# A change to a kernel

A Trainium2 kernel in raw Bass. Each change is traced through the code before it is run; then its result is given, and at the end why.

## The inputs

From the reference program:

~~~python
kernel_name = 'mk_prb_d1_jaxref_r4_321df6'
_drawn_inputs = setup_inputs
def setup_inputs(seed: int=0):
    np.random.seed(seed)
    _w = jnp.asarray
    def _L0_attn_setup():
        import jax, jax.numpy as jnp
        import numpy as np
        NUM_HEADS = 16
        ROPE_BASE = 10000.0
        def _rotate_half(x):
            half = x.shape[-1] // 2
            x1, x2 = (x[..., :half], x[..., half:])
            return jnp.concatenate((-x2, x1), axis=-1)
        def _rope_cos_sin(seq_len, dim, dtype):
            inv_freq = 1.0 / ROPE_BASE ** (jnp.arange(0, dim, 2, dtype=jnp.float32) / dim)
            t = jnp.arange(seq_len, dtype=jnp.float32)
            freqs = jnp.einsum('i,j->ij', t, inv_freq)
            emb = jnp.concatenate((freqs, freqs), axis=-1)
            return (emb.astype(dtype), None)
        key = jax.random.key(seed)
        k1, k2, k3 = jax.random.split(key, 3)
        B, S, D = (4, 256, 512)
        return {'hidden_states': jax.random.normal(k1, (B, S, D), dtype=jnp.float32), 'w_qkv': jax.random.normal(k2, (3 * D, D), dtype=jnp.float32) * 0.02, 'b_qkv': jax.random.normal(k3, (3 * D,), dtype=jnp.float32) * 0.02}
    _L0_attn_in = _L0_attn_setup()
    def _L0_ffn_setup():
        import jax, jax.numpy as jnp
        import numpy as np
        GROUP_SIZE = 64
        def ternary_quant(w_fp32, g=GROUP_SIZE):
            w = w_fp32.astype(jnp.bfloat16)
            w_g = w.reshape(-1, g)
            scale = jnp.clip(jnp.mean(jnp.abs(w_g), axis=-1, keepdims=True), 1e-08, None)
            q = jnp.clip(jnp.round(w_g / scale), -1, 1)
            w_hat = (q * scale).reshape(w.shape)
            return w + jax.lax.stop_gradient(w_hat - w)
        def rms_norm(x):
            eps = jnp.finfo(x.dtype).eps.astype(jnp.float32)
            xf = x.astype(jnp.float32)
            inv = jax.lax.rsqrt(jnp.mean(xf * xf, axis=-1, keepdims=True) + eps)
            return (xf * inv).astype(x.dtype)
        key = jax.random.key(seed)
        k1, k2, k3 = jax.random.split(key, 3)
        B, S, D = (2, 512, 512)
        H = 4 * D
        x = jax.random.normal(k1, (B, S, D), dtype=jnp.float32).astype(jnp.bfloat16)
        w_gate_up = jax.random.normal(k2, (2 * H, D), dtype=jnp.float32) * 0.02
        w_proj = jax.random.normal(k3, (D, H), dtype=jnp.float32) * 0.02
        return {'x': x, 'w_gate_up': w_gate_up, 'w_proj': w_proj}
    _L0_ffn_in = _L0_ffn_setup()
    _d = {'L0_attn_hidden_states': _L0_attn_in['hidden_states'], 'L0_attn_w_qkv': _L0_attn_in['w_qkv'], 'L0_attn_b_qkv': _L0_attn_in['b_qkv'], 'L0_ffn_w_gate_up': _L0_ffn_in['w_gate_up'], 'L0_ffn_w_proj': _L0_ffn_in['w_proj']}
    _x0 = _d['L0_attn_hidden_states']
    _d['L0_attn_hidden_states'] = jax.random.normal(jax.random.fold_in(jax.random.key(seed), 1), (1, 4096, 512), dtype=_x0.dtype)
    del _x0
    return _d
def setup_inputs(seed=0):
    import zlib
    import numpy as np
    out = dict(_drawn_inputs(seed))
    spreads = {}
    factors = {'L0_attn_w_qkv': 2.983, 'L0_attn_b_qkv': 3.284}
    for name, (base, spread) in spreads.items():
        noise = np.random.default_rng([zlib.crc32(name.encode()), seed]).standard_normal(out[name].shape)
        drawn = base * np.exp(spread * noise) if base else spread * noise
        out[name] = jnp.asarray(drawn.astype(out[name].dtype))
    for name, factor in factors.items():
        out[name] = (out[name] * factor).astype(out[name].dtype)
    return out
~~~

## The kernel

This version passes the check below. Parts that the changes do not touch are left out, as marked.

~~~python
import itertools
from contextlib import ExitStack
import numpy as np
import concourse.bass as bass
from concourse import mybir
ALU = mybir.AluOpType
ACT = mybir.ActivationFunctionType
AX = mybir.AxisListType
F32 = mybir.dt.float32
F32R = mybir.dt.float32r
BF16 = mybir.dt.bfloat16
P = 128
T = 4096
D = 512
HEADS = 16
HD = D // HEADS
HID = 4 * D
G = 512
NG = T // G
TPG = G // P
NT = T // P
KT = D // P
HT = HID // P
QKT = 2 * D // P
QUANT = 2 * HID * KT * P // P + HT * D
QC = QUANT // G
QPG = QC // NG
QGROUP = 64
GU_COLS = 2 * HT * KT * P
DMA = 16
MASKED = -1.0e30
SCALE = 1.0 / float(np.sqrt(np.float32(HD)))
LN_EPS = 1e-5
RMS_EPS = float(np.finfo(np.float32).eps)
ROT = [(i + HD // 2) % HD for i in range(HD)]
def declare(nc):
    dram = lambda name, shape, dt: nc.dram_tensor(name, shape, dt, kind="Internal").ap()
    return dict(
        xn=dram("xn_split", [NG, 2, P, KT, G], F32),
        wt=dram("w_ternary", [NG, P, QPG * G], F32),
        qk=dram("qk_split", [2, 2, HEADS // 8, 2, P, T], F32),
        v=dram("v_tokens", [NT, P, D], F32),
        y=dram("y_heads", [HEADS, P, NT, HD], F32),
    )
class Own:
    def __init__(self, eng, sem, start=0):
        self.eng, self.sem, self.start, self.n = eng, sem, start, 0
    def step(self, ins):
        self.later(ins)
        self.wait()
    def later(self, ins):
        self.n += 1
        ins.then_inc(self.sem, 1)
    def wait(self):
        self.eng.wait_ge(self.sem, self.start + self.n)
def constants(nc, ctx, K):
    sb = lambda name, shape, dt: ctx.enter_context(nc.sbuf_tensor(name, shape, dt))
    K["ident"] = sb("ident", [P, P], F32)
    K["identr"] = sb("identr", [P, P], F32R)
    K["mask_q"] = sb("mask_q", [P, P], F32R)
# ... lines 61 to 64 left out
    K["const_step"] = ctx.enter_context(nc.semaphore("const_step"))
    K["const_ready"] = ctx.enter_context(nc.semaphore("const_ready"))
    dblock = ExitStack()
    with dblock:
        draft = lambda name: dblock.enter_context(nc.sbuf_tensor(name, [P, P], F32))
# ... lines 70 to 72 left out
        def _(pool):
            own = Own(pool, K["const_step"])
            own.step(pool.memset(K["ident"][:, :], 0.0))
            own.step(pool.memset(upper[:, :], 0.0))
            own.step(pool.memset(lower[:, :], 0.0))
            own.step(pool.memset(K["fold"][:, :], 0.0))
            own.step(pool.memset(K["block1"][:, :], 0.0))
            own.step(pool.memset(K["block1"][0:QGROUP, 0:QGROUP], 1.0))
            own.step(pool.memset(K["block1"][QGROUP:P, QGROUP:P], 1.0))
            own.step(pool.memset(K["ones_hd"][:, :], 1.0))
            own.step(pool.affine_select(out=K["ident"][:, :], in_=K["ident"][:, :], compare_op=ALU.not_equal,
                                        fill=1.0, base=0, pattern=[[-1, P]], channel_multiplier=1))
            own.step(pool.affine_select(out=upper[:, :], in_=upper[:, :], compare_op=ALU.is_ge,
                                        fill=MASKED, base=0, pattern=[[-1, P]], channel_multiplier=1))
            own.step(pool.affine_select(out=lower[:, :], in_=lower[:, :], compare_op=ALU.is_ge,
                                        fill=MASKED, base=0, pattern=[[1, P]], channel_multiplier=-1))
            for to, frm in ((K["identr"], K["ident"]), (K["mask_q"], upper), (K["mask_k"], lower)):
                own.step(pool.tensor_copy(to[:, :], frm[:, :]))
            for a in range(P // HD):
                own.step(pool.affine_select(out=K["fold"][:, :], in_=K["fold"][:, :],
                                            compare_op=ALU.not_equal, fill=1.0, base=-HD * a,
                                            pattern=[[-1, HD]], channel_multiplier=1))
def project(nc, K, S, x, w_qkv, b_qk, b_v, rope, w_mlp):
    cols = QPG * G
    WQ_CHUNKS = KT * 3 * D // cols
    SLOTS = TPG + QKT
    PJ = 4
    EB = 4
    CHUNK_AT = {0: 0, 1: 1, 3: 2, 5: 3, 7: 4, 9: 5}
    STATS_AT, ROOT_AT, APPLY_AT = 4, 5, 8
    BIAS = (16 + 1) * DMA
    assert WQ_CHUNKS <= 2 and QPG % 3 == 0 and sorted(CHUNK_AT.values()) == list(range(QPG))
    ctx = ExitStack()
    with ctx:
        sb = lambda name, shape, dt: ctx.enter_context(nc.sbuf_tensor(name, shape, dt))
        ps = lambda name, shape, dt: ctx.enter_context(nc.psum_tensor(name, shape, dt))
        sem = lambda name: ctx.enter_context(nc.semaphore(name))
# ... lines 110 to 172 left out
        KC = KT // WQ_CHUNKS
# ... lines 174 to 182 left out
        def half_rows(w, k, e):
            at = D * (e % 2) + P * (e // 2)
            return w[:, k, at:at + P]
        @block.sync
        def _(sp):
            sp.dma_start(xg[0][:, :, :], x[0]).then_inc(x_loaded[0], DMA)
            for c in range(WQ_CHUNKS):
                sp.dma_start(wq[c][:, :], w_qkv[:, c * cols:(c + 1) * cols]).then_inc(wqkv_loaded[c], DMA)
            sp.dma_start(bv[:, :], b_v.broadcast_to([P, D])).then_inc(bias_loaded, DMA)
            for ab in range(2):
                for c in range(2):
                    for hh in range(4):
                        to, frm = 64 * c + 16 * hh, 32 * hh + 16 * (hh % 2 ^ ab)
                        sp.dma_start(bqk[to:to + 16, ab:QKT:2], b_qk[frm:frm + 16, c:QKT:2],
                                     allow_slow_non_contiguous=True).then_inc(bias_loaded, DMA)
            sp.dma_start(cs[0][:, :, :], rope[0]).then_inc(cs_loaded[0], DMA)
            sp.wait_ge(wqkv_split, WQ_CHUNKS)
            sp.dma_start(wq[0][:, :], w_mlp[0]).then_inc(wq_loaded[0], DMA)
            for g in range(NG):
                b = g % 2
                if g + 1 < NG:
                    if g >= 1:
                        sp.wait_ge(wa_ready, QPG * g)
                    sp.dma_start(wq[1 - b][:, :], w_mlp[g + 1]).then_inc(wq_loaded[1 - b], DMA)
                    if g >= 1:
                        sp.wait_ge(tr_ready, TPG * g)
                    sp.dma_start(xg[1 - b][:, :, :], x[g + 1]).then_inc(x_loaded[1 - b], DMA)
                    if g >= 1:
                        sp.wait_ge(e_read, QKT * g)
                    sp.dma_start(cs[1 - b][:, :, :], rope[g + 1]).then_inc(cs_loaded[1 - b], DMA)
                for t in range(TPG):
                    sp.wait_ge(v_read, TPG * g + t + 1)
                    sp.dma_start(S["v"][TPG * g + t], vt[t][:, :]).then_inc(v_stored[t], DMA)
                sp.wait_ge(xlo_ready, TPG * (g + 1))
                sp.dma_start(S["xn"][g, 0], x_hi[b][:, :, :].bitcast(F32)).then_inc(xn_stored[b], DMA)
                sp.dma_start(S["xn"][g, 1], x_lo[b][:, :, :].bitcast(F32)).then_inc(xn_stored[b], DMA)
                for e in range(QKT):
                    qk, o, ab = e // 4, e // 2 % 2, e % 2
                    sp.wait_ge(elo_ready, QKT * g + e + 1)
                    for part, src in ((0, e_hi), (1, e_lo)):
                        dst = S["qk"][qk, part, o, ab]
                        sp.dma_start(dst[:, g * G:(g + 1) * G], src[e % EB][:, :].bitcast(F32)).then_inc(e_stored[e % EB], DMA)
                sp.wait_ge(wqo_ready, QPG * (g + 1))
                sp.dma_start(S["wt"][g], wqo[:, :].bitcast(F32)).then_inc(wqo_stored, DMA)
            for s in v_stored:
                sp.wait_ge(s, NG * DMA)
            for s in xn_stored:
                sp.wait_ge(s, NG * DMA)
            for s in e_stored:
                sp.wait_ge(s, 2 * NG * QKT // EB * DMA)
            sp.wait_ge(wqo_stored, NG * DMA)
# ... lines 234 to 404 left out
        def _(act):
            def x_high(g, t):
                act.wait_ge(tr_ready, TPG * g + t + 1)
                act.activation(x_hi[g % 2][:, :, t * P:(t + 1) * P], tr[t % 2][:, :, :], ACT.Copy).then_inc(xhi_ready, 1)
            def rows_hi(g, e):
                n = QKT * g + e
                act.wait_ge(er_ready, n + 1)
                if n >= EB:
                    act.wait_ge(e_stored[e % EB], 2 * (n // EB) * DMA)
                    act.wait_ge(elo_ready, n - EB + 1)
                act.activation(e_hi[e % EB][:, :], er[e % EB][:, :], ACT.Copy).then_inc(ehi_ready, 1)
            def widen(g, k):
                if k == 0 and g >= 1:
                    act.wait_ge(wqo_stored, g * DMA)
                act.wait_ge(wo_ready, QPG * g + k + 1)
                act.activation(wqo[:, k * G:(k + 1) * G], wo[k % 3][:, :], ACT.Copy).then_inc(wqo_ready, 1)
            act.wait_ge(var_ready, 1)
            act.activation(sd[:, :], ve[:, :], ACT.Sqrt).then_inc(sd_ready, 1)
# ... lines 423 to 470 left out
        def _(pe):
# ... lines 472 to 478 left out
            def transposes(g, t):
# ... lines 480 to 483 left out
                for k in range(KT):
                    last = pe.transpose(tr[t % 2][:, k, :], xg[g % 2][:, t, k * P:(k + 1) * P], K["ident"][:, :])
                last.then_inc(tr_ready, 1)
            def v_tile(g, t):
# ... lines 488 to 498 left out
                last.then_inc(v_ready, 1)
            def rows(g, e):
                b = g % 2
                bank_free(SLOTS * g + TPG + e - PJ)
                out = pj[(TPG + e) % PJ][:, :]
                for k in range(KT):
                    pe.matmul(out, half_rows(w_hi, k, e), x_hi[b][:, k, :], start=(k == 0), stop=False)
                    pe.matmul(out, half_rows(w_hi, k, e), x_lo[b][:, k, :], start=False, stop=False)
                    last = pe.matmul(out, half_rows(w_lo, k, e), x_hi[b][:, k, :], start=False, stop=(k == KT - 1))
                last.then_inc(e_ready, 1)
            for t in range(2):
                transposes(0, t)
            for g in range(NG):
                for s in range(SLOTS):
# ... lines 513 to 516 left out
                    else:
                        if s == SLOTS - 1 and g + 1 < NG:
                            for t in range(2):
                                transposes(g + 1, t)
                        rows(g, s - TPG)
                    if s in CHUNK_AT:
                        k = CHUNK_AT[s]
                        n = QPG * g + k
                        pe.wait_ge(wa_ready, n + 1)
                        if n >= 2:
                            pe.wait_ge(wm_ready, n - 1)
                        pe.matmul(qs[k % 2][:, :], K["block1"][:, :], wa[k % 3][:, :], start=True,
                                  stop=True).then_inc(qsum_ready, 1)
def mlp(nc, K, S, x):
    ctx = ExitStack()
    with ctx:
        sb = lambda name, shape, dt: ctx.enter_context(nc.sbuf_tensor(name, shape, dt))
        ps = lambda name, shape, dt: ctx.enter_context(nc.psum_tensor(name, shape, dt))
        sem = lambda name: ctx.enter_context(nc.semaphore(name))
# ... lines 536 to 572 left out
        def _(sp):
            for s in y_stored:
                sp.sem_inc(s, DMA)
            sp.dma_start(x_hi[:, :, :].bitcast(F32), S["xn"][0, 0]).then_inc(xn_loaded, DMA)
            sp.dma_start(x_lo[:, :, :].bitcast(F32), S["xn"][0, 1]).then_inc(xn_loaded, DMA)
            sp.dma_start(wt[:, 0:KT * P].bitcast(F32), S["wt"][0][:, 0:KT * P]).then_inc(gate_loaded, DMA)
            sp.dma_start(wt[:, KT * P:cols].bitcast(F32), S["wt"][0][:, KT * P:]).then_inc(wt_loaded[0], DMA)
            for c in range(1, NG):
                sp.dma_start(wt[:, c * cols:(c + 1) * cols].bitcast(F32), S["wt"][c]).then_inc(wt_loaded[c], DMA)
            with sp.Fori(0, NG) as g:
                sp.wait_ge(y_ready, TPG * g + 2)
                sp.dma_start(xr[:, :, :], x[g]).then_inc(xr_loaded, DMA)
                sp.wait_ge(gu_ready, 2 * HT * (g + 1))
                nxt = (g + 1) % NG
                sp.dma_start(x_hi[:, :, :].bitcast(F32), S["xn"][nxt, 0]).then_inc(xn_loaded, DMA)
                sp.dma_start(x_lo[:, :, :].bitcast(F32), S["xn"][nxt, 1]).then_inc(xn_loaded, DMA)
                for t in range(TPG):
                    sp.wait_ge(y_ready, TPG * g + t + 3)
                    sp.dma_start(S["y"][:, :, TPG * g + t, :].rearrange("h p d -> p h d"),
                                 yt[t % 2][:, :].rearrange("p (h d) -> p h d", d=HD)).then_inc(y_stored[t % 2], DMA)
            for b in range(2):
                sp.wait_ge(y_stored[b], (1 + NT // 2) * DMA)
            sp.wait_ge(xn_loaded, 2 * (NG + 1) * DMA)
        @block.tensor
        def _(pe):
            pe.sem_inc(ss_ready, 1)
            def group(g, first):
                for j in range(HT):
                    for u in range(2):
                        at = (2 * j + u) * KT * P
                        if j == 0 and u == 0:
                            pe.wait_ge(xn_loaded, 2 * DMA * (g + 1))
                        if first and at == 0:
                            pe.wait_ge(gate_loaded, DMA)
                        elif first and (at == KT * P or at % cols < KT * P):
                            pe.wait_ge(wt_loaded[(at + KT * P - 1) // cols], DMA)
                        pe.wait_ge(hf_ready, HT * g + j + 1)
                        out = gu[2 * (j % 2) + u][:, :]
                        for k in range(KT):
                            w = wt[:, at + k * P:at + (k + 1) * P]
                            pe.matmul(out, w, x_hi[:, k, :], start=(k == 0), stop=False)
                            last = pe.matmul(out, w, x_lo[:, k, :], start=False, stop=(k == KT - 1))
                        last.then_inc(gu_ready, 1)
                for t in range(TPG):
                    tok = slice(t * P, (t + 1) * P)
                    pe.wait_ge(y_ready, TPG * g + t + 1)
                    for j in range(HT):
                        at = GU_COLS + j * D
                        if first and t == 0 and (j == 0 or at % cols < D):
                            pe.wait_ge(wt_loaded[at // cols], DMA)
                        if t == 0:
                            pe.wait_ge(hl_ready, HT * g + j + 3)
                        w = wt[:, at:at + D]
                        pe.matmul(pr[t % 2][:, :], h_hi[:, j, tok], w, start=(j == 0), stop=False)
                        last = pe.matmul(pr[t % 2][:, :], h_lo[:, j, tok], w, start=False, stop=(j == HT - 1))
                    last.then_inc(pr_ready, 1)
                    if t == 0:
                        pe.wait_ge(sqa_step, HT * (g + 1) + 2)
                        for s in range(TPG):
                            last = pe.matmul(pss[:, s:s + 1], sqa[:, s * P:(s + 1) * P], K["ones_hd"][:, 0:1],
                                             start=True, stop=True)
                        last.then_inc(ss_ready, 1)
            group(0, True)
            with pe.Fori(1, NG) as g:
                group(g, False)
        @block.scalar
        def _(act):
            act.sem_inc(sq_ready, 2)
            with act.Fori(0, NG) as g:
                for j in range(HT + 1):
                    if j < HT:
                        act.wait_ge(gu_ready, 2 * (HT * g + j) + 1)
                        act.wait_ge(hf_ready, HT * g + j + 1)
                        act.activation(sg[j % 2][:, :], gu[2 * (j % 2)][:, :], ACT.Silu).then_inc(silu_ready, 1)
                    if j >= 1:
                        act.wait_ge(hf_ready, HT * g + j + 2)
                        act.activation(h_hi[:, j - 1, :], hf[(j - 1) % 2][:, :], ACT.Copy).then_inc(hh_ready, 1)
                        act.wait_ge(sqa_step, HT * g + j)
                        act.activation(sq[(j - 1) % 2][:, :], hf[(j - 1) % 2][:, :],
                                       ACT.Square).then_inc(sq_ready, 1)
                act.wait_ge(ms_ready, g + 1)
                act.activation(sd[:, :], ms[:, :], ACT.Sqrt).then_inc(msd_ready, 1)
        @block.gpsimd
        def _(pool):
            pool.sem_inc(sqa_step, 2)
            with pool.Fori(0, NG) as g:
                for j in range(HT):
                    pool.wait_ge(sq_ready, HT * g + j + 3)
                    if j == 0:
                        pool.wait_ge(ss_ready, g + 1)
                        pool.sem_inc(gate, 1)
                        pool.tensor_copy(sqa[:, :], sq[0][:, :]).then_inc(sqa_step, 1)
                    else:
                        pool.wait_ge(sqa_step, HT * g + j + 2)
                        pool.tensor_tensor(sqa[:, :], sqa[:, :], sq[j % 2][:, :], ALU.add).then_inc(sqa_step, 1)
        DVE_STEPS = 5
        @block.vector
        def _(dve):
            dve.sem_inc(hf_ready, 2)
            dve.sem_inc(hl_ready, 2)
            dve.sem_inc(y_ready, 2)
            with dve.Fori(0, NG) as g:
                own = Own(dve, dve_step, DVE_STEPS * g)
                for j in range(HT + 1):
                    if j < HT:
                        dve.wait_ge(silu_ready, HT * g + j + 1)
                        dve.wait_ge(gu_ready, 2 * (HT * g + j) + 2)
                        dve.wait_ge(sq_ready, HT * g + j + 1)
                        dve.wait_ge(hl_ready, HT * g + j + 1)
                        dve.tensor_tensor(hf[j % 2][:, :], sg[j % 2][:, :], gu[2 * (j % 2) + 1][:, :],
                                          ALU.mult).then_inc(hf_ready, 1)
                    if j >= 1:
                        dve.wait_ge(hh_ready, HT * g + j)
                        dve.tensor_tensor(h_lo[:, j - 1, :], hf[(j - 1) % 2][:, :], h_hi[:, j - 1, :].bitcast(F32),
                                          ALU.subtract).then_inc(hl_ready, 1)
                dve.wait_ge(ss_ready, g + 2)
                dve.tensor_scalar(ms[:, :], pss[:, :], 1.0 / HID, RMS_EPS, ALU.mult, ALU.add).then_inc(ms_ready, 1)
                dve.wait_ge(msd_ready, g + 1)
                own.step(dve.reciprocal(r1[:, :], sd[:, :]))
                own.step(dve.tensor_tensor(r2[:, :], r1[:, :], ms[:, :], ALU.mult))
                own.step(dve.scalar_tensor_tensor(out=r3[:, :], in0=r2[:, :], scalar=1.0, in1=sd[:, :],
                                                  op0=ALU.mult, op1=ALU.add))
                own.step(dve.tensor_scalar(r1[:, :], r3[:, :], 0.5, None, ALU.mult))
                own.step(dve.reciprocal(inv[:, :], r1[:, :]))
                dve.wait_ge(xr_loaded, DMA * (g + 1))
                for t in range(TPG):
                    dve.wait_ge(pr_ready, TPG * g + t + 1)
                    dve.wait_ge(y_stored[t % 2], (TPG // 2 * g + t // 2 + 1) * DMA)
                    dve.scalar_tensor_tensor(out=yt[t % 2][:, :], in0=pr[t % 2][:, :], scalar=inv[:, t:t + 1],
                                             in1=xr[:, t, :], op0=ALU.mult, op1=ALU.add).then_inc(y_ready, 1)
def attend(nc, K, S, out):
    ORDER = (7, 6, 1, 0, 5, 2, 4, 3)
    SUMMED = (4, 5, 6, 7)
    QUADS = NG * (NG + 1) // 2
    RUN = HEADS * QUADS
    MAXES = TPG * QUADS
    LEAD = 14
    AHEAD = LEAD * TPG
    RING = 10
    GROUPS = 4
    BANKS = 3
    FOLD_LAG = 3
    ROWS = 3 * HD
    MROWS = 2
    LOADS = 13 * DMA
    quads = [(h, k, g, q) for h in range(HEADS) for k, g in enumerate(ORDER) for q in range(g + 1)]
    chunks = [(h, k, g, t, c) for h in range(HEADS) for k, g in enumerate(ORDER) for t in range(TPG)
              for c in range(g + 1)]
    ends = {chunks.index((h, k, g, TPG - 1, g)): NG * h + k for h in range(HEADS) for k, g in enumerate(ORDER)}
    begins = [quads.index((h, k, g, 0)) for h in range(HEADS) for k, g in enumerate(ORDER)]
    def diagonal(n):
        return quads[n][3] == quads[n][2]
    def pooled(n):
        _, _, g, q = quads[n]
        return q < (g - 1 if g in SUMMED else g)
    values_by = [0]
    adds_by = [0]
    for n in range(RUN):
        values_by.append(values_by[-1] + (not diagonal(n)))
        adds_by.append(adds_by[-1] + pooled(n))
    copied_by = [0]
    for h in range(HEADS):
        for g in ORDER:
            copied_by.append(copied_by[-1] + (g > 0))
    def freed(n):
        kk = NG * quads[n][0] + quads[n][1]
        return 0 if pooled(n) else kk + 1
    def coming(n):
        return [p for p in range(AHEAD + TPG * n, AHEAD + TPG * (n + 1)) if p < len(chunks)]
    ended = {}
    for n in range(RUN):
        for p in coming(n):
            if p in ends:
                ended[n] = ends[p]
    ahead_groups = sum(at < AHEAD for at in ends)
    fold_after, turn_in = {}, {}
    for n in range(RUN - 1):
        if diagonal(n):
            at = max([n + FOLD_LAG] + [f + 2 for f in fold_after])
            if at + 2 < RUN:
                fold_after[at], turn_in[at + 1] = n, n
    tail = [n for n in range(RUN) if diagonal(n) and n not in fold_after.values()]
    def together(n):
        _, _, g, q = quads[n]
        if q == g or (q % 2 == 0 and q < g - 1):
            return []
        return [n - 1, n] if q % 2 else [n]
    def group(n):
        return NG * quads[n][0] + quads[n][1]
    rows_at, limit = {}, RUN
    for n in sorted(ended, reverse=True):
        at = min(limit - 1, begins[ended[n]] - 3)
        while at in fold_after or at in turn_in or at - 1 in turn_in:
            at -= 1
        assert at >= n + 2
        rows_at[at], limit = ended[n], at
    ctx = ExitStack()
    with ctx:
        sb = lambda name, shape, dt: ctx.enter_context(nc.sbuf_tensor(name, shape, dt))
        ps = lambda name, shape, dt: ctx.enter_context(nc.psum_tensor(name, shape, dt))
        sem = lambda name: ctx.enter_context(nc.semaphore(name))
        kst = [sb(f"kst{b}", [P, T], F32R) for b in range(2)]
        qst = [sb(f"qst{b}", [P, T], F32R) for b in range(2)]
        vh = [sb(f"vh{b}", [P, NT, HD], F32) for b in range(2)]
        yh = [sb(f"yh{b}", [P, NT, HD], F32) for b in range(2)]
        pt = [sb(f"p{b}", [P, TPG, G], F32) for b in range(RING)]
        pmax = [sb(f"pmax{b}", [P, TPG, NG], F32) for b in range(2)]
        gmax = [sb(f"gmax{b}", [P, TPG], F32) for b in range(GROUPS)]
        nm = [sb(f"nm{b}", [P, TPG, MROWS], F32R) for b in range(GROUPS)]
        acc = [sb(f"acc{b}", [P, 2, G], F32) for b in range(GROUPS)]
        ot = [sb(f"ot{b}", [P, G], F32) for b in range(GROUPS)]
        folds = sb("folds", [P, 2 * P], F32)
        rec = sb("rec", [P, TPG], F32)
        st = [ps(f"st{b}", [P, G], F32) for b in range(BANKS)]
        mx = [ps(f"mx{b}", [P, G], F32) for b in range(BANKS)]
        pv = ps("pv", [P, G], F32)
        misc = ps("misc", [P, G], F32)
        num, den = misc[:, 0:P], misc[:, P:2 * P]
        turned = misc[:, 2 * P:].rearrange("p (k n) -> p k n", k=2)
        ones_set = sem("ones_set")
        qkv_loaded = [sem(f"qkv_loaded{b}") for b in range(2)]
        y_loaded = [sem(f"y_loaded{b}") for b in range(2)]
        out_stored = [sem(f"out_stored{b}") for b in range(2)]
        mx_ready, mx_read = sem("mx_ready"), sem("mx_read")
        gmax_ready = sem("gmax_ready")
        nm_ready, nmt_ready, qrow_ready = sem("nm_ready"), sem("nmt_ready"), sem("qrow_ready")
        st_ready, p_ready = sem("st_ready"), sem("p_ready")
        pv_done = sem("pv_done")
        sum_done = sem("sum_done")
        o_copied = sem("o_copied")
        fold_done = sem("fold_done")
        fold_read = sem("fold_read")
        folded_ready = sem("folded_ready")
        turn_done = sem("turn_done")
        out_ready = sem("out_ready")
        dve_step, pool_step = sem("a_dve_step"), sem("a_pool_step")
        pool_gate = sem("pool_gate")
        block = ctx.enter_context(nc.Block())
        def width(n, j):
            return slice(j * P if diagonal(n) else 0, G)
        @block.sync
        def _(sp):
            out_v = out.rearrange("(t p) (h d) -> h p t d", p=P, d=HD)
            for h in range(HEADS):
                b = h % 2
                if h >= 2:
                    sp.wait_ge(fold_done, NG * (h - 1))
                block = slice(HD // 2 * (h % 8), HD // 2 * (h % 8 + 1))
                for ab in range(2):
                    at = HD // 2 * ab
                    for rows, part in ((0, 0), (1, 0), (2, 1)):
                        to = slice(rows * HD + at, rows * HD + at + HD // 2)
                        sp.dma_start(qst[b][to, :].bitcast(F32), S["qk"][0, part, h // 8, ab, block, :]).then_inc(qkv_loaded[b], DMA)
                    for rows, part in ((0, 0), (1, 1), (2, 0)):
                        to = slice(rows * HD + at, rows * HD + at + HD // 2)
                        sp.dma_start(kst[b][to, :].bitcast(F32), S["qk"][1, part, h // 8, ab, block, :]).then_inc(qkv_loaded[b], DMA)
                sp.dma_start(vh[b][:, :, :], S["v"][:, :, h * HD:(h + 1) * HD].rearrange("n p d -> p n d")).then_inc(qkv_loaded[b], DMA)
                if h >= 2:
                    sp.wait_ge(out_ready, h - 1)
                    sp.dma_start(out_v[h - 2], yh[b][:, :, :]).then_inc(out_stored[b], DMA)
                    sp.wait_ge(out_stored[b], h // 2 * DMA)
                sp.dma_start(yh[b][:, :, :], S["y"][h]).then_inc(y_loaded[b], DMA)
            for h in (HEADS - 2, HEADS - 1):
                sp.wait_ge(out_ready, h + 1)
                sp.dma_start(out_v[h], yh[h % 2][:, :, :]).then_inc(out_stored[h % 2], DMA)
            for b in range(2):
                sp.wait_ge(out_stored[b], HEADS // 2 * DMA)
        @block.tensor
        def _(pe):
            def max_chunk(p):
                h, _, g, t, kc = chunks[p]
                b = h % 2
                q = slice(g * G + t * P, g * G + (t + 1) * P)
                w = (t + 1) * P if kc == g else G
                if p % MAXES == 0:
                    pe.wait_ge(qkv_loaded[b], LOADS * (1 + h // 2))
                if p >= BANKS:
                    pe.wait_ge(mx_read, p - BANKS + 1)
                last = pe.matmul(mx[p % BANKS][:, 0:w], qst[b][0:ROWS, q], kst[b][0:ROWS, kc * G:kc * G + w],
                                 start=True, stop=kc < g)
                if kc == g:
                    last = pe.matmul(mx[p % BANKS][:, w - P:w], K["identr"][:, :], K["mask_q"][:, :],
                                     start=False, stop=True)
                last.then_inc(mx_ready, 1)
            def turn_maxima(kk):
                pe.wait_ge(nm_ready, kk + 1)
                for t in range(TPG):
                    last = pe.transpose(misc[0:MROWS, t * P:(t + 1) * P], nm[kk % GROUPS][:, t, :].bitcast(F32),
                                        K["ident"][:, :])
                last.then_inc(nmt_ready, 1)
            def scores(n, j):
                h, _, g, q = quads[n]
                m, b = TPG * n + j, h % 2
                if j == 0 and q == 0:
                    pe.wait_ge(qrow_ready, group(n) + 1)
                if m >= BANKS:
                    pe.wait_ge(p_ready, m - BANKS + 1)
                kb, w, bank = TPG * q + j, width(n, j), st[m % BANKS]
                last = pe.matmul(bank[:, w], kst[b][0:ROWS + MROWS, kb * P:(kb + 1) * P],
                                 qst[b][0:ROWS + MROWS, g * G + w.start:(g + 1) * G], start=True, stop=q < g)
                if q == g:
                    last = pe.matmul(bank[:, w.start:w.start + P], K["identr"][:, :], K["mask_k"][:, :],
                                     start=False, stop=True)
                last.then_inc(st_ready, 1)
            def values(n):
                h, _, g, q = quads[n]
                pe.wait_ge(p_ready, TPG * (n + 1))
                if q == 0 and copied_by[group(n)] > 0:
                    pe.wait_ge(o_copied, copied_by[group(n)])
                for j in range(TPG):
                    last = pe.matmul(pv[j * HD:(j + 1) * HD, :], vh[h % 2][:, TPG * q + j, :], pt[n % RING][:, j, :],
                                     start=(q == 0), stop=(q == g - 1), skip_group_check=True)
                last.then_inc(pv_done, 1)
            def fold_group(n):
                h, _, g, _ = quads[n]
                kk, p = group(n), pt[n % RING]
                pe.wait_ge(p_ready, TPG * (n + 1))
                if g > 0:
                    pe.wait_ge(o_copied, copied_by[kk + 1])
                    for t in range(TPG):
                        pe.matmul(num[t * HD:(t + 1) * HD, :], K["fold"][:, :], ot[kk % GROUPS][:, t * P:(t + 1) * P],
                                  start=True, stop=False, skip_group_check=True)
                for s in range(TPG + 1):
                    for c in range(TPG):
                        tile = slice(c * HD, (c + 1) * HD)
                        if s <= c:
                            j, t = s, c
                            last = pe.matmul(num[tile, :], vh[h % 2][:, TPG * g + j, :], p[:, j, t * P:(t + 1) * P],
                                             start=(g == 0 and j == 0), stop=(j == t), skip_group_check=True)
                        else:
                            j, t = s - c - 1, TPG - 1 - c
                            last = pe.matmul(den[tile, :], K["ones_hd"][:, :], p[:, j, t * P:(t + 1) * P],
                                             start=(j == 0), stop=(g == 0 and j == t), skip_group_check=True)
                if g in SUMMED:
                    for j in range(TPG):
                        for c in range(TPG):
                            t = TPG - 1 - c
                            pe.matmul(den[c * HD:(c + 1) * HD, :], K["ones_hd"][:, :],
                                      pt[(n - 1) % RING][:, j, t * P:(t + 1) * P], start=False, stop=False,
                                      skip_group_check=True)
                if g > 0:
                    pe.wait_ge(sum_done, adds_by[n])
                    for half in range(2):
                        for c in range(TPG):
                            t = TPG - 1 - c
                            last = pe.matmul(den[c * HD:(c + 1) * HD, :], K["ones_hd"][:, :],
                                             acc[kk % GROUPS][:, half, t * P:(t + 1) * P], start=False,
                                             stop=(half == 1), skip_group_check=True)
                last.then_inc(fold_done, 1)
            def turn_group(n):
                pe.wait_ge(folded_ready, group(n) + 1)
                for k in range(2):
                    last = pe.transpose(turned[:, k, :], folds[:, k * P:(k + 1) * P], K["ident"][:, :])
                last.then_inc(turn_done, 1)
            pe.wait_ge(ones_set, 2)
            waiting = []
            for p in range(AHEAD):
                max_chunk(p)
                if p in ends:
                    waiting.append((p + BANKS + 1, ends[p]))
                if waiting and (p == waiting[0][0] or p == AHEAD - 1):
                    kk = waiting.pop(0)[1]
                    if kk >= 1:
                        pe.wait_ge(qrow_ready, kk)
                    turn_maxima(kk)
            assert not waiting
            for j in range(TPG):
                scores(0, j)
            rows_free, folds_free = ahead_groups, 0
            for n in range(RUN):
                ahead = coming(n)
                for j in range(TPG):
                    if n + 1 < RUN:
                        scores(n + 1, j)
                    if j < len(ahead):
                        max_chunk(ahead[j])
                if n in rows_at:
                    pe.wait_ge(qrow_ready, rows_free)
                    if folds_free > 0:
                        pe.wait_ge(fold_read, folds_free)
                    turn_maxima(rows_at[n])
                    rows_free = rows_at[n] + 1
                if n in turn_in:
                    turn_group(turn_in[n])
                for m in together(n):
                    values(m)
                if n in fold_after:
                    pe.wait_ge(qrow_ready, rows_free)
                    if folds_free > 0:
                        pe.wait_ge(fold_read, folds_free)
                    fold_group(fold_after[n])
                    folds_free = group(fold_after[n]) + 1
            for n in tail:
                pe.wait_ge(fold_read, folds_free)
                fold_group(n)
                turn_group(n)
                folds_free = group(n) + 1
        @block.scalar
        def _(act):
            def rows(kk):
                b, g = kk // NG % 2, ORDER[kk % NG]
                act.wait_ge(nmt_ready, kk + 1)
                act.activation(qst[b][ROWS:ROWS + MROWS, g * G:(g + 1) * G], misc[0:MROWS, :], ACT.Copy).then_inc(qrow_ready, 1)
            def exps(n, blocks):
                old = n - RING
                for j in blocks:
                    act.wait_ge(st_ready, TPG * n + j + 1)
                    if j == 0 and old >= 0:
                        if freed(old) > 0:
                            act.wait_ge(fold_done, freed(old))
                        else:
                            act.wait_ge(pv_done, values_by[old + 1])
                            act.wait_ge(sum_done, adds_by[old + 1])
                    w = width(n, j)
                    act.activation(pt[n % RING][:, j, w], st[(TPG * n + j) % BANKS][:, w], ACT.Exp,
                                   scale=SCALE).then_inc(p_ready, 1)
            def copy_products(n):
                kk = group(n)
                act.wait_ge(pv_done, values_by[n + 1])
                if kk >= GROUPS:
                    act.wait_ge(fold_done, kk - GROUPS + 1)
                act.activation(ot[kk % GROUPS][:, :], pv[:, :], ACT.Copy).then_inc(o_copied, 1)
            def unload_fold(n):
                kk = group(n)
                act.wait_ge(fold_done, kk + 1)
                if kk >= 1:
                    act.wait_ge(turn_done, kk)
                act.activation(folds[:, :], misc[:, 0:2 * P], ACT.Copy).then_inc(folded_ready, 1)
            for kk in range(ahead_groups):
                rows(kk)
            exps(0, range(TPG))
            for n in range(RUN):
                if n + 1 < RUN:
                    exps(n + 1, range(0, 2))
                if n in turn_in:
                    unload_fold(turn_in[n])
                if n >= 1 and diagonal(n) and quads[n][2] > 0:
                    copy_products(n - 1)
                if n + 1 < RUN:
                    exps(n + 1, range(2, TPG))
                if n in rows_at:
                    rows(rows_at[n])
            for n in tail:
                unload_fold(n)
        @block.vector
        def _(dve):
            own = Own(dve, dve_step)
            def max_chunk(p):
                _, k, g, t, kc = chunks[p]
                w = (t + 1) * P if kc == g else G
                dve.wait_ge(mx_ready, p + 1)
                dve.reduce_max(pmax[k % 2][:, t, kc:kc + 1], mx[p % BANKS][:, 0:w], axis=AX.X).then_inc(mx_read, 1)
            def group_max(p):
                kk = ends[p]
                g = ORDER[kk % NG]
                dve.wait_ge(mx_read, p + 1)
                if kk >= GROUPS:
                    dve.wait_ge(nm_ready, kk - GROUPS + 1)
                dve.tensor_reduce(gmax[kk % GROUPS][:, :], pmax[kk % 2][:, :, 0:g + 1], axis=AX.X, op=ALU.max,
                                  negate=True).then_inc(gmax_ready, 1)
            def add_output(n, step):
                h, k, g, _ = quads[n]
                kk = group(n)
                products, totals = (turned[:, s, :].rearrange("p (t d) -> p t d", d=HD) for s in range(2))
                if step == 0:
                    dve.wait_ge(turn_done, kk + 1)
                    own.later(dve.reciprocal(rec[:, :], totals[:, :, 0]))
                    return
                if step == 1:
                    own.wait()
                    if k == 0:
                        dve.wait_ge(y_loaded[h % 2], DMA * (h // 2 + 1))
                for t in (2 * step - 2, 2 * step - 1):
                    y = yh[h % 2][:, TPG * g + t, :]
                    last = dve.scalar_tensor_tensor(out=y, in0=products[:, t, :], scalar=rec[:, TPG - 1 - t:TPG - t],
                                                    in1=y, op0=ALU.mult, op1=ALU.add)
                if step == 2:
                    last.then_inc(fold_read, 1)
                    if k == NG - 1:
                        dve.wait_ge(fold_read, kk + 1)
                        dve.sem_inc(out_ready, 1)
            for p in range(AHEAD):
                max_chunk(p)
                if p - 1 in ends:
                    group_max(p - 1)
            for n in range(RUN):
                ahead = coming(n)
                for j in range(TPG):
                    if j < len(ahead):
                        max_chunk(ahead[j])
                        if ahead[j] - 1 in ends:
                            group_max(ahead[j] - 1)
                    if j < 3 and n - 1 in turn_in:
                        add_output(turn_in[n - 1], j)
                if not ahead and len(chunks) - 1 in coming(n - 1):
                    group_max(len(chunks) - 1)
            for n in tail:
                for step in range(3):
                    add_output(n, step)
        @block.gpsimd
        def _(pool):
            for b in range(2):
                pool.memset(kst[b][ROWS:ROWS + MROWS, :].bitcast(F32), 1.0).then_inc(ones_set, 1)
            own = Own(pool, pool_step)
            def add(out, a, b):
                own.step(pool.tensor_tensor(out, a, b, ALU.add))
            def negate(kk):
                parts, m = nm[kk % GROUPS], gmax[kk % GROUPS]
                pool.wait_ge(gmax_ready, kk + 1)
                if kk >= GROUPS:
                    pool.wait_ge(nmt_ready, kk - GROUPS + 1)
                pool.sem_inc(pool_gate, 1)
                own.step(pool.tensor_copy(parts[:, :, 0], m[:, :]))
                pool.tensor_tensor(parts[:, :, 1], m[:, :], parts[:, :, 0].bitcast(F32),
                                   ALU.subtract).then_inc(nm_ready, 1)
            for kk in range(ahead_groups):
                negate(kk)
            for n in range(RUN):
                if n - 1 in ended:
                    negate(ended[n - 1])
                if not pooled(n):
                    continue
                _, _, g, q = quads[n]
                kk = group(n)
                e, a = pt[n % RING], acc[kk % GROUPS]
                if q == 0:
                    pool.wait_ge(p_ready, TPG * n + 4)
                    if kk >= GROUPS:
                        pool.wait_ge(fold_done, kk - GROUPS + 1)
                    add(a[:, :, :], e[:, 0:2, :], e[:, 2:4, :])
                else:
                    pool.wait_ge(p_ready, TPG * n + 2)
                    add(a[:, :, :], a[:, :, :], e[:, 0:2, :])
                    pool.wait_ge(p_ready, TPG * n + 4)
                    add(a[:, :, :], a[:, :, :], e[:, 2:4, :])
                pool.sem_inc(sum_done, 1)
def _rope_tables():
# ... lines 1110 to 1114 left out
    rows = np.tile(both, (1, 1, P // HD))
    return np.ascontiguousarray(rows.reshape(2, NG, G, P).transpose(1, 3, 0, 2)).astype(np.float32)
def build(nc, x, w_qkv, b_qk, b_v, w_mlp, rope, out):
    S = declare(nc)
    K = {}
# ... lines 1120 to 1126 left out
def kernel(L0_attn_hidden_states, L0_attn_w_qkv, L0_attn_b_qkv, L0_ffn_w_gate_up, L0_ffn_w_proj):
    import concourse.bacc as _bacc
    from concourse.bass_utils import run_bass_kernel_spmd as _run
    x = np.ascontiguousarray(np.asarray(L0_attn_hidden_states).reshape(T, D))
    w = np.asarray(L0_attn_w_qkv).reshape(HEADS, 3, HD, KT, P).transpose(4, 3, 1, 0, 2)
    w_qkv = np.ascontiguousarray(w.reshape(P, KT * 3 * D))
    b = np.asarray(L0_attn_b_qkv).reshape(HEADS, 3, HD).transpose(1, 0, 2)
    b_qk = np.ascontiguousarray(b[:2].reshape(QKT, P).T)
    b_v = np.ascontiguousarray(b[2].reshape(1, D))
# ... lines 1136 to 1140 left out
    args = [nc.dram_tensor(n, a.shape, mybir.dt.from_np(a.dtype), kind="ExternalInput").ap() for n, a in arrays.items()]
    out = nc.dram_tensor("out", (T, D), F32, kind="ExternalOutput").ap()
# ... lines 1143 to 1146 left out
~~~

## The check

Each version is built for the chip and then run in the instruction-level simulator with its race detector on. The run must end, and the outputs must be finite and agree with the reference within bounds. A version can fail by a data race, a semaphore race, a deadlock, NaN or inf, wrong values, a read of memory that it has not written, or a refusal by the build. The simulator fills memory that was never written with NaN and refuses most reads of bytes that still belong to an earlier tile.

## Change 1, to the kernel above

~~~diff
--- before.py
+++ after.py
@@ -28,6 +28,7 @@
 QGROUP = 64
 GU_COLS = 2 * HT * KT * P
 DMA = 16
+MROWS = 2
 MASKED = -1.0e30
 SCALE = 1.0 / float(np.sqrt(np.float32(HD)))
 LN_EPS = 1e-5
@@ -41,6 +42,7 @@
         qk=dram("qk_split", [2, 2, HEADS // 8, 2, P, T], F32),
         v=dram("v_tokens", [NT, P, D], F32),
         y=dram("y_heads", [HEADS, P, NT, HD], F32),
+        nm=dram("max_rows", [HEADS * NG, MROWS, G], F32),
     )
 class Own:
     def __init__(self, eng, sem, start=0):
@@ -706,14 +708,14 @@
     QUADS = NG * (NG + 1) // 2
     RUN = HEADS * QUADS
     MAXES = TPG * QUADS
-    LEAD = 14
+    LEAD = 18
+    STORE_LEAD, LOAD_LEAD = 7, 4
     AHEAD = LEAD * TPG
     RING = 10
     GROUPS = 4
     BANKS = 3
     FOLD_LAG = 3
     ROWS = 3 * HD
-    MROWS = 2
     LOADS = 13 * DMA
     quads = [(h, k, g, q) for h in range(HEADS) for k, g in enumerate(ORDER) for q in range(g + 1)]
     chunks = [(h, k, g, t, c) for h in range(HEADS) for k, g in enumerate(ORDER) for t in range(TPG)
@@ -759,13 +761,10 @@
         return [n - 1, n] if q % 2 else [n]
     def group(n):
         return NG * quads[n][0] + quads[n][1]
-    rows_at, limit = {}, RUN
-    for n in sorted(ended, reverse=True):
-        at = min(limit - 1, begins[ended[n]] - 3)
-        while at in fold_after or at in turn_in or at - 1 in turn_in:
-            at -= 1
-        assert at >= n + 2
-        rows_at[at], limit = ended[n], at
+    store_at, load_at = {}, {}
+    for n, kk in ended.items():
+        assert n + 2 <= begins[kk] - STORE_LEAD
+        store_at[begins[kk] - STORE_LEAD], load_at[begins[kk] - LOAD_LEAD] = kk, kk
     ctx = ExitStack()
     with ctx:
         sb = lambda name, shape, dt: ctx.enter_context(nc.sbuf_tensor(name, shape, dt))
@@ -778,7 +777,7 @@
         pt = [sb(f"p{b}", [P, TPG, G], F32) for b in range(RING)]
         pmax = [sb(f"pmax{b}", [P, TPG, NG], F32) for b in range(2)]
         gmax = [sb(f"gmax{b}", [P, TPG], F32) for b in range(GROUPS)]
-        nm = [sb(f"nm{b}", [P, TPG, MROWS], F32R) for b in range(GROUPS)]
+        nm = [sb(f"nm{b}", [P, MROWS, TPG], F32R) for b in range(GROUPS)]
         acc = [sb(f"acc{b}", [P, 2, G], F32) for b in range(GROUPS)]
         ot = [sb(f"ot{b}", [P, G], F32) for b in range(GROUPS)]
         folds = sb("folds", [P, 2 * P], F32)
@@ -795,7 +794,9 @@
         out_stored = [sem(f"out_stored{b}") for b in range(2)]
         mx_ready, mx_read = sem("mx_ready"), sem("mx_read")
         gmax_ready = sem("gmax_ready")
-        nm_ready, nmt_ready, qrow_ready = sem("nm_ready"), sem("nmt_ready"), sem("qrow_ready")
+        nm_ready = sem("nm_ready")
+        row_stored = [sem(f"row_stored{b}") for b in range(GROUPS)]
+        row_loaded = [sem(f"row_loaded{b}") for b in range(GROUPS)]
         st_ready, p_ready = sem("st_ready"), sem("p_ready")
         pv_done = sem("pv_done")
         sum_done = sem("sum_done")
@@ -854,17 +855,12 @@
                     last = pe.matmul(mx[p % BANKS][:, w - P:w], K["identr"][:, :], K["mask_q"][:, :],
                                      start=False, stop=True)
                 last.then_inc(mx_ready, 1)
-            def turn_maxima(kk):
-                pe.wait_ge(nm_ready, kk + 1)
-                for t in range(TPG):
-                    last = pe.transpose(misc[0:MROWS, t * P:(t + 1) * P], nm[kk % GROUPS][:, t, :].bitcast(F32),
-                                        K["ident"][:, :])
-                last.then_inc(nmt_ready, 1)
             def scores(n, j):
                 h, _, g, q = quads[n]
                 m, b = TPG * n + j, h % 2
                 if j == 0 and q == 0:
-                    pe.wait_ge(qrow_ready, group(n) + 1)
+                    kk = group(n)
+                    pe.wait_ge(row_loaded[kk % GROUPS], DMA * (kk // GROUPS + 1))
                 if m >= BANKS:
                     pe.wait_ge(p_ready, m - BANKS + 1)
                 kb, w, bank = TPG * q + j, width(n, j), st[m % BANKS]
@@ -925,20 +921,11 @@
                     last = pe.transpose(turned[:, k, :], folds[:, k * P:(k + 1) * P], K["ident"][:, :])
                 last.then_inc(turn_done, 1)
             pe.wait_ge(ones_set, 2)
-            waiting = []
             for p in range(AHEAD):
                 max_chunk(p)
-                if p in ends:
-                    waiting.append((p + BANKS + 1, ends[p]))
-                if waiting and (p == waiting[0][0] or p == AHEAD - 1):
-                    kk = waiting.pop(0)[1]
-                    if kk >= 1:
-                        pe.wait_ge(qrow_ready, kk)
-                    turn_maxima(kk)
-            assert not waiting
             for j in range(TPG):
                 scores(0, j)
-            rows_free, folds_free = ahead_groups, 0
+            folds_free = 0
             for n in range(RUN):
                 ahead = coming(n)
                 for j in range(TPG):
@@ -946,18 +933,11 @@
                         scores(n + 1, j)
                     if j < len(ahead):
                         max_chunk(ahead[j])
-                if n in rows_at:
-                    pe.wait_ge(qrow_ready, rows_free)
-                    if folds_free > 0:
-                        pe.wait_ge(fold_read, folds_free)
-                    turn_maxima(rows_at[n])
-                    rows_free = rows_at[n] + 1
                 if n in turn_in:
                     turn_group(turn_in[n])
                 for m in together(n):
                     values(m)
                 if n in fold_after:
-                    pe.wait_ge(qrow_ready, rows_free)
                     if folds_free > 0:
                         pe.wait_ge(fold_read, folds_free)
                     fold_group(fold_after[n])
@@ -969,10 +949,17 @@
                 folds_free = group(n) + 1
         @block.scalar
         def _(act):
-            def rows(kk):
-                b, g = kk // NG % 2, ORDER[kk % NG]
-                act.wait_ge(nmt_ready, kk + 1)
-                act.activation(qst[b][ROWS:ROWS + MROWS, g * G:(g + 1) * G], misc[0:MROWS, :], ACT.Copy).then_inc(qrow_ready, 1)
+            def store_rows(kk):
+                b = kk % GROUPS
+                act.wait_ge(nm_ready, kk + 1)
+                act.dma_start(S["nm"][kk].rearrange("r (t p) -> p (r t)", p=P),
+                              nm[b][:, :, :].rearrange("p r t -> p (r t)").bitcast(F32),
+                              allow_slow_non_contiguous=True).then_inc(row_stored[b], DMA)
+            def load_rows(kk):
+                b, h, g = kk % GROUPS, kk // NG, ORDER[kk % NG]
+                act.wait_ge(row_stored[b], DMA * (kk // GROUPS + 1))
+                act.dma_start(qst[h % 2][ROWS:ROWS + MROWS, g * G:(g + 1) * G].bitcast(F32),
+                              S["nm"][kk]).then_inc(row_loaded[b], DMA)
             def exps(n, blocks):
                 old = n - RING
                 for j in blocks:
@@ -999,7 +986,9 @@
                     act.wait_ge(turn_done, kk)
                 act.activation(folds[:, :], misc[:, 0:2 * P], ACT.Copy).then_inc(folded_ready, 1)
             for kk in range(ahead_groups):
-                rows(kk)
+                store_rows(kk)
+            for kk in range(ahead_groups):
+                load_rows(kk)
             exps(0, range(TPG))
             for n in range(RUN):
                 if n + 1 < RUN:
@@ -1010,8 +999,10 @@
                     copy_products(n - 1)
                 if n + 1 < RUN:
                     exps(n + 1, range(2, TPG))
-                if n in rows_at:
-                    rows(rows_at[n])
+                if n in load_at:
+                    load_rows(load_at[n])
+                if n in store_at:
+                    store_rows(store_at[n])
             for n in tail:
                 unload_fold(n)
         @block.vector
@@ -1080,10 +1071,10 @@
                 parts, m = nm[kk % GROUPS], gmax[kk % GROUPS]
                 pool.wait_ge(gmax_ready, kk + 1)
                 if kk >= GROUPS:
-                    pool.wait_ge(nmt_ready, kk - GROUPS + 1)
+                    pool.wait_ge(row_stored[kk % GROUPS], DMA * (kk // GROUPS))
                 pool.sem_inc(pool_gate, 1)
-                own.step(pool.tensor_copy(parts[:, :, 0], m[:, :]))
-                pool.tensor_tensor(parts[:, :, 1], m[:, :], parts[:, :, 0].bitcast(F32),
+                own.step(pool.tensor_copy(parts[:, 0, :], m[:, :]))
+                pool.tensor_tensor(parts[:, 1, :], m[:, :], parts[:, 0, :].bitcast(F32),
                                    ALU.subtract).then_inc(nm_ready, 1)
             for kk in range(ahead_groups):
                 negate(kk)
~~~

### Trace

1. The hunks in order.
 - `MROWS` moves to module level, value still 2.
 - `declare` gains DRAM `nm`, [128, 2, 512].
 - `LEAD` goes 14 to 18, so `AHEAD` = 72. `STORE_LEAD` = 7 and `LOAD_LEAD` = 4 are new.
 - `rows_at` gives way to `store_at` and `load_at`.
 - `nm` tiles in SBUF go from [P, TPG, MROWS] to [P, MROWS, TPG].
 - `nmt_ready` and `qrow_ready` go. `row_stored[4]` and `row_loaded[4]` arrive.
 - PE loses `turn_maxima` and its `misc` writes. `scores` waits on `row_loaded`.
 - PE's preamble and main loop lose the `qrow_ready` waits.
 - ACT's `rows` becomes `store_rows` (SBUF to DRAM) and `load_rows` (DRAM to `qst` rows 96:98).
 - ACT's preamble stores all ahead groups, then loads them all. Its main loop loads, then stores.
 - Pool's `negate` waits on `row_stored` and writes the new layout.

2. Schedule numbers. `ORDER` = (7, 6, 1, 0, 5, 2, 4, 3). Group g has g+1 quads and 4(g+1) chunks. Head 0 chunks are: g=7, 0..31; g=6, 32..59; g=1, 60..67; g=0, 68..71; g=5, 72..95. The keys of `ends` therefore start 31, 59, 67, 71, 95. `ahead_groups = sum(at < AHEAD for at in ends)` is 4 with AHEAD 72. With the old AHEAD of 56 it was 1.

3. Does the new assert hold? Group kk ends at chunk 4·(begins[kk]+g+1) − 1, so its n is begins[kk]+g+1−19. The condition `n + 2 <= begins[kk] - STORE_LEAD` becomes g ≤ 9, and g is at most 7. First case: kk=4, end 95, n=(95−72)//4=5, begins=18, so 7 ≤ 11. All keys of each dictionary are distinct since begins are distinct. The assert passes.

4. Is the store legal? `S["nm"][kk].rearrange("r (t p) -> p (r t)", p=P)` has r step 512 and t step 128 with count 4, so (r t) merges to one step of 128, count 8. The SBUF side is 128 partitions by 8 contiguous elements. Both sides are F32 [128, 8]. An element per descriptor gives about 1024 over 16 engines, far below 65,535. ACT is an HWDGE issuer in the Trainium skill's DMA page, and no cast is asked. The load is [2, 512] to [2, 512] F32, into rows 96:98. It is legal as well.

5. Is the value mapping kept? Row r, column t·128+p receives nm[p, r, t]. The old transpose put nm[p, t, r] at misc[r, t·128+p]. It is the same layout, with the halves in r=0 and r=1 written by `parts[:, 0, :]` and `parts[:, 1, :]`.

6. Pool `negate(kk)`, kk < 4: `gmax_ready >= kk+1`, no reuse wait, four separate tiles. For kk=4: `row_stored[0] >= 16`, which is the full count of the store of kk=0, so the nm tile is free. The store of kk=4 needs `nm_ready >= 5`, issued after that wait. The counts agree.

7. Could the preamble fill or stall? DVE runs
 `for p in range(AHEAD): max_chunk(p)` with `if p - 1 in ends: group_max(p - 1)`.
 At p=32 it does `group_max(31)`, at p=60 `group_max(59)`, at p=68 `group_max(67)`. The last p is 71, and p−1=70 is no end. So the loop ends with `gmax_ready` = 3. Group 3, ending at chunk 71, has not been reduced although `ahead_groups` counts it.

8. Where is `group_max(71)` issued? In the main loop at n=0, j=0: `ahead` = 72..75, `max_chunk(72)` first, then `ahead[j] - 1 in ends` gives `group_max(71)`. `max_chunk(72)` begins with `dve.wait_ge(mx_ready, p + 1)`, that is `mx_ready >= 73`. VectorE's queue is strict FIFO in the Trainium skill's PSUM page, and the wait sits in front of `group_max(71)` in its stream.

9. Who raises `mx_ready` to 73? PE's preamble issues `max_chunk` 0..71, giving 72. Then come `scores(0, 0)`..`scores(0, 3)`, then at n=0, j=0 `scores(1, 0)`, and only then `max_chunk(72)`. `scores(0, 0)` has j=0, q=0, kk=0, so it waits `row_loaded[0] >= 16`.

10. Who raises `row_loaded[0]`? Only `load_rows(0)` on ACT. ACT's preamble is `for kk in range(ahead_groups): store_rows(kk)` followed by the load loop. `store_rows(0)`, (1) and (2) need `nm_ready` 1, 2, 3, which Pool gives. `store_rows(3)` has `act.wait_ge(nm_ready, 4)`, ahead of `load_rows(0)`.

11. Who raises `nm_ready` to 4? Pool `negate(3)`, after `pool.wait_ge(gmax_ready, 4)`. By step 8 that needs `mx_ready >= 73`. The circle is: PE at `row_loaded[0]`, ACT at `nm_ready >= 4`, Pool at `gmax_ready >= 4`, DVE at `mx_ready >= 73`, and back to PE.

12. Might something else break the circle? `mx_ready` is incremented only by PE `max_chunk`. `gmax_ready` is incremented only by `group_max`, and `nm_ready` only by `negate`. The catch-up line `if not ahead and len(chunks) - 1 in coming(n - 1)` serves only the final chunk. The sync queue takes no part: its h=0 and h=1 loads need no such semaphore. In the old version the end at 31 was below 55, so `group_max(31)` fell inside the preamble. The new LEAD places an end at exactly AHEAD−1.

13. Remaining places. Reuse of `qst` rows 96:98 two heads later: ACT has waited `st_ready` for quads long after the old head's scores before `load_rows`, so the read is over. `load_rows(kk)` follows the full `row_stored` count for its own store, so the DRAM read is ordered. `row_loaded[b]` for kk+4 is issued at begins[kk+4]−4. The smallest distance between begins four groups apart is 12 (2+1+6+3), so PE's earlier wait has passed. `misc` loses one writer, and `fold_group` still waits `fold_read` before reuse. None of these faults comes before the circle.

14. Weighing. Addresses, layouts and semaphore counts of the DMA round trip close. The preamble does not: group 3 counts as ahead, but its reduction is placed behind chunk 72, which PE issues only after scores that need ACT to get past group 3. It holds on every schedule, early in `attend`, before any output is stored. The forecast is a deadlock.

Verdict before the run: it deadlocks (chance of passing: 2 in 100).

### Result

The version deadlocked.

~~~text
DeadlockException: Deadlock detected!
simulate(): machine quiescent with 52 timeline(s) still parked — deadlock:
  core 0 I-25186: parked on SemWait { wait: SyncWait { sync_type: semaphore, id: 181, ant_name: Some("nm_ready"), wait_mode: sem_ge_imm, wait_value: Some(4), wait_reg: None }, receive_overhead_ns: 4 }
  core 0 I-32112: parked on SemWait { wait: SyncWait { sync_type: semaphore, id: 178, ant_name: Some("mx_ready"), wait_mode: sem_ge_imm, wait_value: Some(73), wait_reg: None }, receive_overhead_ns: 7 }
  core 0 I-37913: parked on SemWait { wait: SyncWait { sync_type: semaphore, id: 180, ant_name: Some("gmax_ready"), wait_mode: sem_ge_imm, wait_value: Some(4), wait_reg: None }, receive_overhead_ns: 8 }
[cut]
~~~

## Trying a fix

Steps 7 to 11 found it. The message's `nm_ready` 4 is ACT's `store_rows(3)`, `mx_ready` 73 is VectorE's `max_chunk(72)`, and `gmax_ready` 4 is Pool's `negate(3)`. The rest is cut. The repair must reduce group 3 before `max_chunk(72)`, exactly once, since `ahead_groups` counts it.

~~~diff
--- before.py
+++ after.py
@@ -1047,4 +1047,6 @@
                 if p - 1 in ends:
                     group_max(p - 1)
+            if AHEAD - 1 in ends:
+                group_max(AHEAD - 1)
             for n in range(RUN):
                 ahead = coming(n)
@@ -1052,5 +1054,5 @@
                     if j < len(ahead):
                         max_chunk(ahead[j])
-                        if ahead[j] - 1 in ends:
+                        if ahead[j] > AHEAD and ahead[j] - 1 in ends:
                             group_max(ahead[j] - 1)
                     if j < 3 and n - 1 in turn_in:
~~~

`group_max(71)` now needs only `mx_read` at 72, which the preamble supplies, so `gmax_ready` reaches 4 and `row_loaded[0]` can rise. The guard drops only the duplicate at chunk 72, so later counts stay right. The new risk is a fault in the DRAM round trip that the deadlock hid. Stores follow `negate` in every group, buffer reuse waits on full DMA counts, and begins four groups apart differ by at least 12, so a pass is likely. Chance of passing: 88 in 100.

The patched version passed the check.

The run confirms that the deadlock is gone and that nothing behind it fails in the simulator; the patched version was not run on a chip. The patch cures the fault and keeps `LEAD = 18` and the whole DRAM round trip. "The repair must reduce group 3 before `max_chunk(72)`" is too strong: issuing `load_rows(0)` and `exps(0, range(TPG))` ahead of `store_rows(3)` on ACT would also open the circle. `load_rows(0)` alone would not do, because `scores(0, 3)` waits for `p_ready >= 1`, which the first exponential of quad 0 raises. The code shows no other place to mend.

## Why change 1 failed

No engine passes its own wait, so work that others need must not stand behind a wait that itself depends on that work. The rule comes from the code and the message. Before the change, `AHEAD` was 56 and the one group counted ended at chunk 31, so its delayed reduction fell inside the preamble. A chip would hang too (not run); the Trainium skill's page on hangs names unsatisfiable semaphore waits as a usual cause.

The trace in hindsight. The forecast was right. Steps 7 and 8 decided it, and steps 9 to 11 close the circle. Recounting bears out the assert bound g ≤ 9, n=5 for kk=4 and the smallest distance of 12 in step 13. The failing run stopped before the reuse questions of step 13 arose. The patched version, which keeps the same stores, loads and counts, settles them for the simulator, and likewise the legality of the transfers in step 4. The deadlock rests on no left-out line.

To carry over. When a prologue length changes, check that every group counted as finished inside it has its last delayed step (here `if p - 1 in ends`) inside it too, or at least ahead of every wait that depends on that step. An end at exactly `AHEAD - 1` is counted, but its reduction is postponed behind work that waits on it.
